# A change to a kernel

A Trainium2 kernel in raw Bass. Each change is traced through the code before it is run; then its result is given, and at the end why.

## The inputs

From the reference program:

~~~python
kernel_name = 'mk_gnn_preln_d1_gnn_r8_5683ff'
_drawn_inputs = setup_inputs
def setup_inputs(seed: int=0):
    np.random.seed(seed)
    _w = jnp.asarray
    def _rec_inputs():
        import jax
        import jax.numpy as jnp
        _gk = jax.random.key(seed)
        x = -8.776e-05 + 1 * jax.random.normal(jax.random.fold_in(_gk, 1), (1250, 512), jnp.float32)
        src = jax.random.randint(jax.random.fold_in(_gk, 2), (40000,), 0, 1250, jnp.int32)
        dst = jnp.minimum((1250 * jax.random.uniform(jax.random.fold_in(_gk, 3), (40000,)) ** 2.0).astype(jnp.int32), 9999)
        _o = jnp.argsort(dst, stable=True)
        src = src[_o]
        dst = dst[_o]
        return (x, src, dst)
    x, src, dst = _rec_inputs()
    def _L0_gnn_setup():
        import jax, jax.numpy as jnp
        import numpy as np
        N_NODES = 1250
        N_EDGES = 20000
        D_FEAT = 512
        OUT_CH = 512
        key = jax.random.key(seed)
        k1, k2, k3, k4 = jax.random.split(key, 4)
        x = jax.random.normal(k1, (N_NODES, D_FEAT), dtype=jnp.float32)
        edge_index = jax.random.randint(k2, (N_EDGES, 2), 0, N_NODES, dtype=jnp.int64)
        W = jax.random.normal(k3, (OUT_CH, 2 * D_FEAT), dtype=jnp.float32) / np.sqrt(2 * D_FEAT)
        b = jax.random.normal(k4, (OUT_CH,), dtype=jnp.float32) * 0.01
        return {'x': x, 'edge_index': edge_index, 'num_local_nodes': N_NODES, 'W': W, 'b': b}
    _L0_gnn_all = _L0_gnn_setup()
    _L0_gnn_in = {k: v for k, v in _L0_gnn_all.items() if k in ('W', 'b')}
    del _L0_gnn_all
    return {'x': x, 'src': src, 'dst': dst, 'L0_gnn_W': _L0_gnn_in['W'], 'L0_gnn_b': _L0_gnn_in['b']}
def setup_inputs(seed=0):
    import zlib
    import numpy as np
    out = dict(_drawn_inputs(seed))
    spreads = {}
    factors = {'L0_gnn_b': 4.142}
    for name, (base, spread) in spreads.items():
        noise = np.random.default_rng([zlib.crc32(name.encode()), seed]).standard_normal(out[name].shape)
        drawn = base * np.exp(spread * noise) if base else spread * noise
        out[name] = jnp.asarray(drawn.astype(out[name].dtype))
    for name, factor in factors.items():
        out[name] = (out[name] * factor).astype(out[name].dtype)
    return out
~~~

## The kernel

This version passes the check below.

~~~python
from contextlib import ExitStack
import concourse.bass as bass
from concourse import mybir
ALU = mybir.AluOpType
ACT = mybir.ActivationFunctionType
F32 = mybir.dt.float32
F16 = mybir.dt.float16
BF16 = mybir.dt.bfloat16
F32R = mybir.dt.float32r
I32 = mybir.dt.int32
P = 128
EPS = 1e-5
GROUP = 2
def bass_gnn_edge_messages(nc, x, src, dst, wt, bias, out):
    N, D = x.shape
    (E,) = src.shape
    KC = D // P
    NB = -(-N // P)
    LAST = N - (NB - 1) * P
    EP = max(p for p in range(1, P + 1) if E % p == 0)
    EC = E // EP
    GS = GROUP * P
    NG = (E + NB * (GS - 1)) // GS
    NT = NG * GROUP
    assert NT <= 512 and EC % NB == 0 and D == 512 and N <= 2048
    FRACTION, BIAS = 23, 127
    NODE_EXP = BIAS - P // 2
    LOW = 10
    B = 8
    BATCHES = EC // B
    RB = 5
    EARLY = 2
    PAIRS = (NB - EARLY) // 2
    BPT = BATCHES // PAIRS
    FIRST = BPT // 4 * 2
    RG = 6
    RM = 4
    WG = 2
    T = 12
    TURNS = NG // T
    GATHER_AHEAD = 2
    EVEN_LAG = 2
    ODD_LAG = 1
    SPLIT_LAG = 2
    SUM_LAG = 3
    ADD_LAG = 4
    assert GROUP == 2 and T % RG == 0 and T % RM == 0 and RG % WG == 0 and NG % WG == 0 and 2 * RM <= 2 * KC
    assert (NB - EARLY) % 2 == 0 and BATCHES % PAIRS == 0 and BPT % RB == 0
    v_rows = nc.dram_tensor("v_rows", [N, D], F32, kind="Internal").ap()
    with ExitStack() as ctx:
        def sb(name, shape, dt):
            return ctx.enter_context(nc.sbuf_tensor(name, shape, dt))
        def sem(name):
            return ctx.enter_context(nc.semaphore(name))
        bank = [ctx.enter_context(nc.psum_tensor(f"bank{i}", [P, 512], F32)) for i in range(8)]
        acc = sb("acc", [P, NB, D], F32)
        w_sb = sb("w_sb", [P, 2 * KC, D], F32)
        b_sb = sb("b_sb", [P, D], F32)
        iota1 = sb("iota1", [P, P], F32)
        iota16 = sb("iota16", [P, NT], F16)
        pcol = sb("pcol", [P, 1], F32)
        ident = sb("ident", [P, P], F32)
        earlier = sb("earlier", [P, P], F32)
        ones = sb("ones", [P, EC], F32)
        zeros = sb("zeros", [EP, P], F16)
        iota_b = sb("iota_b", [P, P, B], F16)
        group_no = sb("group_no", [P, NG], F32)
        eps_col = sb("eps_col", [P, 1], F32)
        src_i = sb("src_i", [EP, EC], I32)
        dst_i = sb("dst_i", [EP, EC], I32)
        tmp_i = sb("tmp_i", [EP, EC], I32)
        dst_1024 = sb("dst_1024", [EP, EC], I32)
        blk_i = sb("blk_i", [EP, EC], I32)
        blk_f = sb("blk_f", [EP, EC], F32)
        node_exp = sb("node_exp", [EP, EC], I32)
        sign = sb("sign", [EP, EC], F32)
        dst_frac = sb("dst_frac", [EP, EC], F32)
        cnt = sb("cnt", [EP, NB], F32)
        pos = sb("pos", [EP, EC], F32)
        pos_i = sb("pos_i", [EP, EC], I32)
        pos_lo = sb("pos_lo", [EP, EC], F16)
        pos_hi = sb("pos_hi", [EP, EC], F32)
        tot_i = sb("tot_i", [P, NB], I32)
        ngr_i = sb("ngr_i", [P, NB], I32)
        ngr = sb("ngr", [P, NB], F32)
        g_end = sb("g_end", [P, NB], F32)
        g_start = sb("g_start", [P, NB], F32)
        off = sb("off", [P, NB], F32)
        gb_f = sb("gb_f", [P, NG], F32)
        gb_i = sb("gb_i", [1, NG], I32)
        end_i = sb("end_i", [1, NB], I32)
        stats = sb("stats", [P, NB, 6], F32)
        mv = sb("mv", [P, NB, 2], F32)
        std = sb("std", [P, NB], F32)
        rstd = sb("rstd", [P, NB], F32)
        nmr = sb("nmr", [P, NB], F32)
        h = sb("h", [P, 2, D], F32)
        hT = sb("hT", [P, 2, D], F32)
        v_out = sb("v_out", [P, 2, D], F32)
        u_f = sb("u_f", [P, 2, D], F32)
        u2 = sb("u2", [P, 2, NB, D], F32R)
        hot_lo = sb("hot_lo", [EP, RB, P, B], F16)
        hot_lo_d = sb("hot_lo_d", [EP, RB, B, P], F16)
        slot_dst = sb("slot_dst", [P, NT], I32)
        node_bits, low_bits, high_bits = (sb(n, [P, NT], I32) for n in ("node_bits", "low_bits", "high_bits"))
        slot_node1 = sb("slot_node1", [P, NT], F32)
        window = sb("window", [P, RG * GROUP], I32)
        ident_r = sb("ident_r", [P, P], F32R)
        hot = sb("hot", [P, RG, GROUP, P], F32R)
        hotT = sb("hotT", [P, 2, GROUP, P], F32R)
        ring = sb("ring", [P, max(RG * GROUP * D * 4, RB * B * NT * 2, 2 * NB * EC * 4) // 4], F32)
        v_t = ring[:, 0:RG * GROUP * D].rearrange("p (r t d) -> p r t d", t=GROUP, d=D)
        msg_high = sb("msg_high", [P, RM, D], F32R)
        msg_low = sb("msg_low", [P, RM, D], F32R)
        pre, msg = w_sb[:, 0:RM, :], w_sb[:, RM:2 * RM, :]
        flat = ring[0:EP, :]
        in_blk, running = (flat[:, n * NB * EC:(n + 1) * NB * EC].rearrange("p (b c) -> p b c", b=NB)
                           for n in range(2))
        hot_hi = flat.bitcast(BF16)[:, 0:RB * B * NT].rearrange("p (m c t) -> p m c t", m=RB, c=B)
        place = bank[0]
        ps_hT, ps_cnt = bank[2], bank[3]
        ps_u, ps_v = bank[4:6], bank[6:8]
        ps_agg, ps_hotT, ps_spread = bank[0:2], bank[2:4], bank[4:8]
        src_in, dst_in, b_in = sem("src_in"), sem("dst_in"), sem("b_in")
        w_in = [sem(f"w_in{i}") for i in range(2)]
        x_in = [sem(f"x_in{i}") for i in range(2)]
        rest_zero = sem("rest_zero")
        first_consts, consts = sem("first_consts"), sem("consts")
        masks = sem("masks")
        dve_step = sem("dve_step")
        counted, summed = sem("counted"), sem("summed")
        mv_ready, std_ready, norm_ready = sem("mv_ready"), sem("std_ready"), sem("norm_ready")
        h_ready, hT_done, hT_ready = sem("h_ready"), sem("hT_done"), sem("hT_ready")
        u_done, v_done = sem("u_done"), sem("v_done")
        u_biased, u_high, u_low = sem("u_biased"), sem("u_high"), sem("u_low")
        v_copied = sem("v_copied")
        v_stored = [sem(f"v_stored{i}") for i in range(2)]
        room = sem("room")
        dst_ready = sem("dst_ready")
        lo_ready, operands_hi, operands_lo = sem("lo_ready"), sem("operands_hi"), sem("operands_lo")
        heads_ready, tables_ready, groups_ready = sem("heads_ready"), sem("tables_ready"), sem("groups_ready")
        window_ready = sem("window_ready")
        v_landed = [[sem(f"v_landed{r}_{t}") for t in range(GROUP)] for r in range(RG)]
        hot_ready, hotT_done, hotT_ready = sem("hot_ready"), sem("hotT_done"), sem("hotT_ready")
        spread = [sem(f"spread{t}") for t in range(GROUP)]
        u_placed, pre_ready = sem("u_placed"), sem("pre_ready")
        msg_ready = [sem(f"msg_ready{t}") for t in range(GROUP)]
        split_ready = sem("split_ready")
        gathers_let = sem("gathers_let")
        summed_groups, added = sem("summed_groups"), sem("added")
        out_stored = sem("out_stored")
        def nth(i, j):
            return i * T + j
        def nth_in_place(i, j):
            return i * (T // RG) + j // RG + 1
        def exists(i, j):
            return not isinstance(i, int) or 0 <= nth(i, j) < NG
        def at_least(i, j, n):
            return not isinstance(i, int) or nth(i, j) >= n
        def turns(eng, step, steps):
            for j in range(T):
                step(0, j)
            with eng.Fori(1, TURNS) as i:
                for j in range(T):
                    step(i, j)
            for k in range(TURNS * T, steps):
                step(k // T, k % T)
        def is_block(g):
            return not isinstance(g, int) or g < NB
        def prepare_turns(eng, block_work, batch, ahead=False, between=None):
            def turn(o):
                for par in range(2):
                    own = range(FIRST) if par == 0 else range(FIRST, BPT)
                    if ahead:
                        block_work(o * 2 + EARLY + par, par, o)
                    for m in own:
                        batch(o * BPT + m, m % RB)
                        if m == own[-1] and not ahead:
                            block_work(o * 2 + EARLY + par, par, o)
            with eng.Fori(0, PAIRS - 1) as o:
                turn(o)
            if between is not None:
                between()
            turn(PAIRS - 1)
        block = ctx.enter_context(nc.Block())
        @block.sync
        def _(sp):
            sp.dma_start(acc[:, 0:EARLY, :], x[0:EARLY * P, :].rearrange("(b p) d -> p b d", p=P)).then_inc(x_in[0], 16)
            sp.dma_start(src_i[:], src.rearrange("(p c) -> p c", p=EP)).then_inc(src_in, 16)
            sp.dma_start(dst_i[:], dst.rearrange("(p c) -> p c", p=EP)).then_inc(dst_in, 16)
            for part in range(2):
                sp.dma_start(w_sb[:, part * KC:(part + 1) * KC, :],
                             wt[part * D:(part + 1) * D, :].rearrange("(c p) o -> p c o", p=P)).then_inc(w_in[part], 16)
            sp.dma_start(acc[:, EARLY:NB - 1, :],
                         x[EARLY * P:(NB - 1) * P, :].rearrange("(b p) d -> p b d", p=P)).then_inc(x_in[1], 16)
            sp.wait_ge(rest_zero, 1)
            sp.dma_start(acc[0:LAST, NB - 1, :], x[(NB - 1) * P:N, :]).then_inc(x_in[1], 16)
            sp.dma_start(b_sb[:], bias.rearrange("(a d) -> a d", a=1).to_broadcast([P, D])).then_inc(b_in, 16)
            for g in range(NB):
                rows = P if g < NB - 1 else LAST
                sp.wait_ge(v_copied, g + 1)
                sp.dma_start(v_rows[g * P:g * P + rows, :], v_out[0:rows, g % 2, :]).then_inc(v_stored[g % 2], 16)
            sp.wait_ge(groups_ready, 2)
            for g in range(NB - 1):
                end = sp.value_load(end_i[0:1, g:g + 1], min_val=1, max_val=NG)
                sp.wait_ge(added, end)
                sp.dma_start(out[g * P:(g + 1) * P, :], acc[:, g, :]).then_inc(out_stored, 16)
            sp.wait_ge(added, NG)
            sp.dma_start(out[(NB - 1) * P:N, :], acc[0:LAST, NB - 1, :]).then_inc(out_stored, 16)
            sp.wait_ge(out_stored, 16 * NB)
        @block.gpsimd
        def _(pool):
            nc.gpsimd.iota(iota1[:], pattern=[[1, P]], base=1, channel_multiplier=0,
                           allow_small_or_imprecise_dtypes=True).then_inc(first_consts, 1)
            nc.gpsimd.iota(pcol[:], pattern=[[1, 1]], base=1, channel_multiplier=1,
                           allow_small_or_imprecise_dtypes=True).then_inc(first_consts, 1)
            nc.gpsimd.memset(acc[:, NB - 1, :], 0.0).then_inc(rest_zero, 1)
            nc.gpsimd.memset(zeros[:], 0.0).then_inc(consts, 1)
            nc.gpsimd.iota(iota16[:], pattern=[[1, NT]], base=0, channel_multiplier=0,
                           allow_small_or_imprecise_dtypes=True).then_inc(consts, 1)
            nc.gpsimd.iota(iota_b[:], pattern=[[1, P], [0, B]], base=0, channel_multiplier=0,
                           allow_small_or_imprecise_dtypes=True).then_inc(consts, 1)
            nc.gpsimd.iota(group_no[:], pattern=[[1, NG]], base=0, channel_multiplier=0,
                           allow_small_or_imprecise_dtypes=True).then_inc(consts, 1)
            for g in range(NB):
                pool.wait_ge(u_high, g + 1)
                nc.gpsimd.tensor_tensor(u2[:, 1, g, :], u_f[:, g % 2, :], u2[:, 0, g, :],
                                        ALU.subtract).then_inc(u_low, 1)
            for par in range(2):
                pool.wait_ge(v_stored[par], 16 * ((NB + 1 - par) // 2))
            pool.wait_ge(window_ready, 1)
            def gather(j, t, **add):
                r = j % RG
                nc.gpsimd.indirect_dma_start(
                    out=v_t[:, r, t, :], out_offset=None, in_=v_rows,
                    in_offset=bass.IndirectOffsetOnAxis(ap=window[:, r * GROUP + t:r * GROUP + t + 1], axis=0),
                    **add).then_inc(v_landed[r][t], 16)
            for j in range(GATHER_AHEAD):
                gather(j, 1)
            def step(i, j):
                pool.wait_ge(u_placed, nth(i, j) + 1)
                pool.sem_inc(gathers_let, 1)
                gather(j, 0, compute_op=ALU.add)
                if exists(i, j + GATHER_AHEAD):
                    if at_least(i, j + GATHER_AHEAD, RG):
                        pool.wait_ge(pre_ready, nth(i, j + GATHER_AHEAD - RG) + 1)
                        pool.sem_inc(gathers_let, 1)
                    gather(j + GATHER_AHEAD, 1)
            turns(pool, step, NG)
        @block.vector
        def _(dve):
            chain = [0]
            def link(ins):
                chain[0] += 1
                ins.then_inc(dve_step, 1)
                dve.wait_ge(dve_step, chain[0])
            def statistics(first, last, part):
                dve.wait_ge(x_in[part], 16 if part == 0 else 32)
                for b in range(first, last):
                    rows = P if b < NB - 1 else LAST
                    ins = nc.vector.bn_stats(stats[0:rows, b, :], acc[0:rows, b, :])
                link(ins)
                for b in range(first, last):
                    rows = P if b < NB - 1 else LAST
                    ins = nc.vector.bn_aggr(mv[0:rows, b, :], stats[0:rows, b, :])
                ins.then_inc(mv_ready, 1)
            def norms(first, last, part):
                dve.wait_ge(std_ready, part + 1)
                link(nc.vector.reciprocal(rstd[:, first:last], std[:, first:last]))
                nc.vector.scalar_tensor_tensor(nmr[:, first:last], mv[:, first:last, 0], -1.0, rstd[:, first:last],
                                               ALU.mult, ALU.mult).then_inc(norm_ready, 1)
            def bias_u(g, par, o):
                dve.wait_ge(u_done, g + 1)
                if o is not None:
                    dve.wait_ge(u_low, g - 1)
                nc.vector.tensor_tensor(u_f[:, par, :], ps_u[par][:], b_sb[:], ALU.add).then_inc(u_biased, 1)
            nc.vector.memset(ones[:], 1.0)
            nc.vector.memset(eps_col[:], EPS)
            nc.vector.memset(mv[:, NB - 1, :], 0.0)
            dve.wait_ge(first_consts, 2)
            nc.vector.tensor_scalar(ident[:], iota1[:], pcol[:], None, ALU.is_equal)
            nc.vector.tensor_scalar(earlier[:], iota1[:], pcol[:], None, ALU.is_gt).then_inc(masks, 1)
            nc.vector.tensor_scalar(ident_r[:], iota1[:], pcol[:], None, ALU.is_equal)
            statistics(0, EARLY, 0)
            dve.wait_ge(src_in, 16)
            nc.vector.tensor_scalar(blk_i[:], src_i[:], 7, None, ALU.arith_shift_right)
            link(nc.vector.tensor_scalar(tmp_i[:], src_i[:], P - 1, FRACTION, ALU.bitwise_and, ALU.logical_shift_left))
            norms(0, EARLY, 0)
            nc.vector.tensor_scalar(node_exp[:], tmp_i[:], float((NODE_EXP + 1) << FRACTION), None, ALU.add)
            link(nc.vector.tensor_copy(blk_f[:], blk_i[:]))
            for b in range(NB):
                last = nc.vector.tensor_scalar(in_blk[:, b, :], blk_f[:], float(b), None, ALU.is_equal)
            link(last)
            for b in range(NB):
                last = nc.vector.tensor_tensor_scan(running[:, b, :], ones[0:EP, 0:EC], in_blk[:, b, :],
                                                    0.0, ALU.mult, ALU.add)
            link(last)
            nc.vector.tensor_copy(cnt[:], running[:, :, EC - 1]).then_inc(counted, 1)
            dve.wait_ge(dst_in, 16)
            nc.vector.tensor_scalar(dst_1024[:], dst_i[:], LOW, None, ALU.arith_shift_right)
            link(nc.vector.tensor_scalar(tmp_i[:], dst_i[:], (1 << LOW) - 1, None, ALU.bitwise_and))
            nc.vector.tensor_scalar(sign[:], dst_1024[:], -2.0, 1.0, ALU.mult, ALU.add)
            link(nc.vector.tensor_scalar(dst_frac[:], tmp_i[:], 2.0 ** -LOW, 1.0, ALU.mult, ALU.add))
            nc.vector.tensor_tensor(dst_frac[:], dst_frac[:], sign[:], ALU.mult).then_inc(dst_ready, 1)
            dve.wait_ge(summed, 1)
            link(nc.vector.tensor_scalar(tot_i[:], ps_cnt[:, 16:16 + NB], float(GS - 1), None, ALU.add))
            link(nc.vector.tensor_scalar(ngr_i[:], tot_i[:], GS.bit_length() - 1, None, ALU.arith_shift_right))
            link(nc.vector.tensor_copy(ngr[:], ngr_i[:]))
            link(nc.vector.tensor_tensor_scan(g_end[:], ones[:, 0:NB], ngr[:], 0.0, ALU.mult, ALU.add))
            link(nc.vector.tensor_tensor(g_start[:], g_end[:], ngr[:], ALU.subtract))
            link(nc.vector.tensor_scalar(off[:], g_start[:], float(GS), -1.0, ALU.mult, ALU.add))
            link(nc.vector.tensor_tensor(off[0:EP, :], off[0:EP, :], ps_cnt[0:EP, 0:NB], ALU.add))
            statistics(EARLY, NB, 1)
            for b in range(NB):
                last = nc.vector.scalar_tensor_tensor(running[:, b, :], running[:, b, :], off[0:EP, b:b + 1],
                                                      in_blk[:, b, :], ALU.add, ALU.mult)
                if b == 0:
                    norms(EARLY, NB, 1)
                    dve.wait_ge(b_in, 16)
                    bias_u(0, 0, None)
            link(last)
            bias_u(1, 1, None)
            link(nc.vector.tensor_reduce(pos[:], running[:].rearrange("p b c -> p c b"),
                                         mybir.AxisListType.X, ALU.add))
            link(nc.vector.tensor_copy(pos_i[:], pos[:]))
            nc.vector.tensor_scalar(blk_i[:], pos_i[:], 7, None, ALU.arith_shift_right)
            link(nc.vector.tensor_scalar(tmp_i[:], pos_i[:], P - 1, None, ALU.bitwise_and))
            nc.vector.tensor_copy(pos_lo[:], tmp_i[:])
            link(nc.vector.tensor_copy(pos_hi[:], blk_i[:]))
            dve.wait_ge(consts, 4)
            def group_blocks():
                link(nc.vector.tensor_scalar(gb_f[:], group_no[:], g_end[:, 0:1], None, ALU.is_ge))
                for b in range(1, NB - 1):
                    link(nc.vector.scalar_tensor_tensor(gb_f[:], group_no[:], g_end[:, b:b + 1], gb_f[:],
                                                        ALU.is_ge, ALU.add))
                nc.vector.tensor_scalar(end_i[:], g_end[0:1, :], 1.0, None, ALU.max).then_inc(groups_ready, 1)
                nc.vector.tensor_copy(gb_i[:], gb_f[0:1, :]).then_inc(groups_ready, 1)
            def batch(m, par):
                dve.wait_ge(room, m + 1)
                cols = bass.ds(m * B, B)
                def over_slots(t):
                    return t[:, cols].rearrange("p (a c) -> p a c", a=1).to_broadcast([EP, P, B])
                nc.vector.tensor_tensor(hot_lo[:, par], iota_b[0:EP], over_slots(pos_lo),
                                        ALU.is_equal).then_inc(lo_ready, 1)
                for c in range(B):
                    col = bass.ds(m * B + c, 1)
                    last = nc.vector.tensor_scalar(hot_hi[:, par, c, :], iota16[0:EP, :], pos_hi[:, col],
                                                   node_exp[:, col].bitcast(F32), ALU.is_equal, ALU.mult)
                last.then_inc(operands_hi, 1)
            prepare_turns(dve, bias_u, batch, between=group_blocks)
            def decode(first, last):
                bits = place[:, first:last].bitcast(I32)
                for field, shift, mask in ((node_bits, FRACTION, 2 * BIAS + 1), (low_bits, FRACTION - LOW, (1 << LOW) - 1),
                                           (high_bits, 31 - LOW, 1 << LOW)):
                    ins = nc.vector.tensor_scalar(field[:, first:last], bits, shift, mask,
                                                  ALU.arith_shift_right, ALU.bitwise_and)
                link(ins)
                nc.vector.tensor_tensor(slot_dst[:, first:last], low_bits[:, first:last], high_bits[:, first:last],
                                        ALU.add).then_inc(heads_ready, 1)
                nc.vector.tensor_scalar(slot_node1[:, first:last], node_bits[:, first:last], -float(NODE_EXP), 0.0,
                                        ALU.add, ALU.max).then_inc(tables_ready, 1)
            dve.wait_ge(room, BATCHES + RB)
            decode(0, RG * GROUP)
            dve.wait_ge(tables_ready, 1)
            def one_hots(i, j):
                if at_least(i, j, RG):
                    dve.wait_ge(summed_groups, nth(i, j - RG) + 1)
                of_slot = slot_node1[:, bass.ds(nth(i, j) * GROUP, GROUP)].rearrange("p (t a) -> p t a", a=1)
                nc.vector.tensor_tensor(hot[:, j % RG], iota1[:].rearrange("p (a n) -> p a n", a=1).to_broadcast([P, GROUP, P]),
                                        of_slot.to_broadcast([P, GROUP, P]), ALU.is_equal).then_inc(hot_ready, 1)
            one_hots(0, 0)
            one_hots(0, 1)
            decode(RG * GROUP, NT)
            dve.wait_ge(tables_ready, 2)
            def step(i, j):
                g = j - ADD_LAG
                if at_least(i, g, 0):
                    b = dve.value_load(gb_i[0:1, bass.ds(nth(i, g), 1)], min_val=0, max_val=NB - 1)
                    dve.wait_ge(summed_groups, nth(i, g) + 1)
                    if at_least(i, g, 1):
                        dve.wait_ge(added, nth(i, g))
                    a = acc[:, bass.ds(b, 1), :].rearrange("p a d -> p (a d)")
                    nc.vector.tensor_tensor(a, a, ps_agg[g % 2][:], ALU.add).then_inc(added, 1)
                if exists(i, j + 2):
                    one_hots(i, j + 2)
                if exists(i, j):
                    dve.wait_ge(v_landed[j % RG][1], 16 * nth_in_place(i, j))
                    dve.wait_ge(spread[1], nth(i, j) + 1)
                    nc.vector.tensor_tensor(pre[:, j % RM, :], v_t[:, j % RG, 1, :], ps_spread[j % 2 * GROUP + 1][:],
                                            ALU.add).then_inc(pre_ready, 1)
                g = j - SPLIT_LAG
                if exists(i, g):
                    dve.wait_ge(msg_ready[1], nth(i, g) + 1)
                    nc.vector.scalar_tensor_tensor(msg_low[:, g % RM, :], pre[:, g % RM, :], 0.0,
                                                   msg_high[:, g % RM, :], ALU.max,
                                                   ALU.subtract).then_inc(split_ready, 1)
            turns(dve, step, NG + ADD_LAG)
        @block.scalar
        def _(act):
            def normalize(g, par):
                nc.scalar.activation(h[:, par, :], acc[:, bass.ds(g, 1), :].rearrange("p a d -> p (a d)"),
                                     ACT.Relu, bias=nmr[:, bass.ds(g, 1)],
                                     scale=rstd[:, bass.ds(g, 1)]).then_inc(h_ready, 1)
            def turned_h(g, par):
                act.wait_ge(hT_done, g + 1)
                nc.scalar.copy(hT[:, par, :], ps_hT[:]).then_inc(hT_ready, 1)
            def parts(g, par, o):
                act.wait_ge(v_done, g + 1)
                if o is not None:
                    act.wait_ge(v_stored[par], 16 * (o + 1))
                nc.scalar.copy(v_out[:, par, :], ps_v[par][:]).then_inc(v_copied, 1)
                act.wait_ge(u_biased, g + 1)
                nc.scalar.copy(u2[:, 0, bass.ds(g, 1), :].rearrange("p a d -> p (a d)"),
                               u_f[:, par, :]).then_inc(u_high, 1)
            act.wait_ge(mv_ready, 1)
            nc.scalar.activation(std[:, 0:EARLY], mv[:, 0:EARLY, 1], ACT.Sqrt, bias=eps_col[:]).then_inc(std_ready, 1)
            act.wait_ge(norm_ready, 1)
            for g in range(EARLY):
                normalize(g, g)
            turned_h(0, 0)
            turned_h(1, 1)
            act.wait_ge(mv_ready, 2)
            nc.scalar.activation(std[:, EARLY:NB], mv[:, EARLY:NB, 1], ACT.Sqrt,
                                 bias=eps_col[:]).then_inc(std_ready, 1)
            act.wait_ge(norm_ready, 2)
            normalize(2, 0)
            normalize(3, 1)
            act.wait_ge(v_done, 1)
            turned_h(2, 0)
            parts(0, 0, None)
            parts(1, 1, None)
            def block_work(g, par, o):
                parts(g, par, o)
                if is_block(g + 1):
                    turned_h(g + 1, 1 - par)
                if is_block(g + 2):
                    normalize(g + 2, par)
            def batch(m, par):
                act.wait_ge(lo_ready, m + 1)
                for c in range(B):
                    ins = nc.scalar.activation(hot_lo_d[:, par, c, :], hot_lo[:, par, :, c], ACT.Copy,
                                               scale=dst_frac[:, bass.ds(m * B + c, 1)])
                ins.then_inc(operands_lo, 1)
            act.wait_ge(dst_ready, 1)
            prepare_turns(act, block_work, batch)
            act.wait_ge(heads_ready, 1)
            nc.scalar.copy(window[:], slot_dst[:, 0:RG * GROUP]).then_inc(window_ready, 1)
            def turned(i, j):
                act.wait_ge(hotT_done, nth(i, j) + 1)
                nc.scalar.copy(hotT[:, j % 2].rearrange("p t n -> p (t n)"),
                               ps_hotT[j % 2][:, 0:GROUP * P]).then_inc(hotT_ready, 1)
            turned(0, 0)
            act.wait_ge(heads_ready, 2)
            def step(i, j):
                if exists(i, j + 1):
                    turned(i, j + 1)
                if exists(i, j):
                    act.wait_ge(spread[0], nth(i, j) + 1)
                    nc.scalar.copy(v_t[:, j % RG, 0, :], ps_spread[j % 2 * GROUP][:]).then_inc(u_placed, 1)
                g = j - ODD_LAG
                if exists(i, g):
                    if not exists(i, j + 1):
                        act.wait_ge(summed_groups, nth(i, g - RM) + 1)
                    act.wait_ge(pre_ready, nth(i, g) + 1)
                    nc.scalar.activation(msg_high[:, g % RM, :], pre[:, g % RM, :], ACT.Relu).then_inc(msg_ready[1], 1)
                g = j - EVEN_LAG
                if exists(i, g):
                    act.wait_ge(v_landed[g % RG][0], 16 * nth_in_place(i, g))
                    nc.scalar.activation(msg[:, g % RM, :], v_t[:, g % RG, 0, :], ACT.Relu).then_inc(msg_ready[0], 1)
                    if g % WG == WG - 1 and exists(i, g + RG):
                        w = (g - WG + 1) % RG * GROUP
                        nc.scalar.copy(window[:, w:w + WG * GROUP],
                                       slot_dst[:, bass.ds(nth(i, g - WG + 1 + RG) * GROUP, WG * GROUP)])
            turns(act, step, NG + EVEN_LAG)
        @block.tensor
        def _(pe):
            def turn_h(g, par):
                pe.wait_ge(h_ready, g + 1)
                for c in range(KC):
                    last = nc.tensor.transpose(ps_hT[:, c * P:(c + 1) * P], h[:, par, c * P:(c + 1) * P], ident[:])
                last.then_inc(hT_done, 1)
            def product(g, par, o, between=None):
                pe.wait_ge(hT_ready, g + 1)
                if o is not None:
                    pe.wait_ge(u_biased, g - 1)
                else:
                    pe.wait_ge(w_in[0], 16)
                for c in range(KC):
                    last = nc.tensor.matmul(ps_u[par][:], hT[:, par, c * P:(c + 1) * P], w_sb[:, c, :],
                                            start=(c == 0), stop=(c == KC - 1))
                last.then_inc(u_done, 1)
                if between is not None:
                    between()
                if o is not None:
                    pe.wait_ge(v_copied, g - 1)
                else:
                    pe.wait_ge(w_in[1], 16)
                for c in range(KC):
                    last = nc.tensor.matmul(ps_v[par][:], hT[:, par, c * P:(c + 1) * P], w_sb[:, KC + c, :],
                                            start=(c == 0), stop=(c == KC - 1))
                last.then_inc(v_done, 1)
            pe.sem_inc(room, RB)
            pe.wait_ge(masks, 1)
            turn_h(0, 0)
            pe.wait_ge(hT_ready, 1)
            turn_h(1, 1)
            def sum_counts():
                pe.wait_ge(counted, 1)
                nc.tensor.matmul(ps_cnt[0:EP, 0:NB], earlier[0:EP, 0:EP], cnt[:], start=True, stop=True)
                nc.tensor.matmul(ps_cnt[:, 16:16 + NB], ones[0:EP, 0:P], cnt[:], start=True, stop=True).then_inc(summed, 1)
            product(0, 0, None, between=sum_counts)
            product(1, 1, None)
            turn_h(2, 0)
            pe.wait_ge(consts, 2)
            nc.tensor.matmul(place[:, 0:NT], zeros[:], iota16[0:EP, :], start=True, stop=False,
                             skip_group_check=True)
            def block_work(g, par, o):
                product(g, par, o)
                if is_block(g + 1):
                    turn_h(g + 1, 1 - par)
            def batch(m, par):
                pe.wait_ge(operands_lo, m + 1)
                pe.wait_ge(operands_hi, m + 1)
                for c in range(B):
                    end = isinstance(m, int) and m == BATCHES - 1 and c == B - 1
                    last = nc.tensor.matmul(place[:, 0:NT], hot_lo_d[:, par, c, :], hot_hi[:, par, c, :],
                                            start=False, stop=end, skip_group_check=True)
                last.then_inc(room, 1)
            prepare_turns(pe, block_work, batch, ahead=True)
            pe.wait_ge(groups_ready, 2)
            pe.wait_ge(u_low, NB)
            def turn_hots(i, j):
                pe.wait_ge(hot_ready, nth(i, j) + 1)
                for t in range(GROUP):
                    last = nc.tensor.matmul(ps_hotT[j % 2][:, t * P:(t + 1) * P], hot[:, j % RG, t, :], ident_r[:],
                                            start=True, stop=True)
                last.then_inc(hotT_done, 1)
            turn_hots(0, 0)
            def step(i, j):
                if exists(i, j + 1):
                    turn_hots(i, j + 1)
                if exists(i, j):
                    b = pe.value_load(gb_i[0:1, bass.ds(nth(i, j), 1)], min_val=0, max_val=NB - 1)
                    pe.wait_ge(hotT_ready, nth(i, j) + 1)
                    if not exists(i, j + 1):
                        pe.wait_ge(pre_ready, nth(i, j) - 1)
                    for t in range(GROUP):
                        for part in range(2):
                            last = nc.tensor.matmul(
                                ps_spread[j % 2 * GROUP + t][:], hotT[:, j % 2, t, :],
                                u2[:, part, bass.ds(b, 1), :].rearrange("p a d -> p (a d)"),
                                start=(part == 0), stop=(part == 1))
                        last.then_inc(spread[t], 1)
                g = j - SUM_LAG
                if at_least(i, g, 0):
                    if not exists(i, j + 1):
                        pe.wait_ge(added, nth(i, g) - 1)
                    pe.wait_ge(split_ready, nth(i, g) + 1)
                    nc.tensor.matmul(ps_agg[g % 2][:], hot[:, g % RG, 1, :], msg_high[:, g % RM, :],
                                     start=True, stop=False)
                    nc.tensor.matmul(ps_agg[g % 2][:], hot[:, g % RG, 1, :], msg_low[:, g % RM, :],
                                     start=False, stop=False)
                    pe.wait_ge(msg_ready[0], nth(i, g) + 1)
                    nc.tensor.matmul(ps_agg[g % 2][:], hot[:, g % RG, 0, :].bitcast(F32), msg[:, g % RM, :],
                                     start=False, stop=True).then_inc(summed_groups, 1)
            turns(pe, step, NG + SUM_LAG)
def kernel(**inputs):
    import numpy as np
    import concourse.bacc as bacc
    from concourse.bass_utils import run_bass_kernel_spmd
    nc = bacc.Bacc("TRN2", target_bir_lowering=False, num_devices=1)
    laid = {
        "x": np.ascontiguousarray(inputs["x"]),
        "src": np.ascontiguousarray(inputs["src"]),
        "dst": np.ascontiguousarray(inputs["dst"]),
        "wt": np.ascontiguousarray(np.asarray(inputs["L0_gnn_W"]).T),
        "bias": np.ascontiguousarray(inputs["L0_gnn_b"]),
    }
    args = {k: nc.dram_tensor(f"in_{k}", a.shape, mybir.dt.from_np(a.dtype), kind="ExternalInput").ap()
            for k, a in laid.items()}
    out = nc.dram_tensor("out_0", laid["x"].shape, F32, kind="ExternalOutput").ap()
    bass_gnn_edge_messages(nc, args["x"], args["src"], args["dst"], args["wt"], args["bias"], out)
    r = run_bass_kernel_spmd(nc, [{f"in_{k}": a for k, a in laid.items()}], core_ids=[0])
    return r.results[0]["out_0"]
~~~

## The check

Each version is built for the chip and then run in the instruction-level simulator with its race detector on. The run must end, and the outputs must be finite and agree with the reference within bounds. A version can fail by a data race, a semaphore race, a deadlock, NaN or inf, wrong values, a read of memory that it has not written, or a refusal by the build. The simulator fills memory that was never written with NaN and refuses most reads of bytes that still belong to an earlier tile.

## Change 1, to the kernel above

~~~diff
--- before.py
+++ after.py
@@ -38,7 +38,7 @@
     WG = 2
     T = 12
     TURNS = NG // T
-    GATHER_AHEAD = 2
+    GATHER_AHEAD = 3
     EVEN_LAG = 2
     ODD_LAG = 1
     SPLIT_LAG = 2
~~~

### Trace

1. The diff has one hunk: `GATHER_AHEAD = 2` becomes 3. It touches only the pool queue's use of that constant: the prologue `for j in range(GATHER_AHEAD): gather(j, 1)` and the part of `step` that issues `gather(j + GATHER_AHEAD, 1)`. Buffers reached are `v_t[:, r, 1, :]`, `window`, `v_rows`; semaphores `v_landed[r][1]`, `pre_ready`, `gathers_let`. No shape or SBUF size changes.

2. Constants: E=40000 gives EP=125, EC=320; N=1250 gives NB=10. NG=(40000+10*255)//256=166, T=12, TURNS=13, with a tail of groups 156 to 165. RG=6. The last `exists(i, j + 3)` is true at group 162, issuing 165. Prologue 0,1,2 plus steps 0 to 162 issuing 3 to 165 covers every group once.

3. Is slot reuse in `v_t` safe? Step n issues the odd half of group n+3 into slot (n+3)%6, last held by group n-3. The pool waits `pre_ready` at nth(i, j+3-6)+1 = n-2, which the vector add of group n-3 raises after reading that slot. At n=3 the wait is for 1, group 0's add. At n=162 it is for 160, group 159's add. The write-after-read on `v_t` closes on that wait.

4. Does `v_landed[r][1]` see two DMAs in flight? The vector queue waits `16 * nth_in_place(i, j)` before the add that raises `pre_ready`; the next gather on that slot starts after it. Each slot and half has its own semaphore, so a count is met only by its own DMA.

5. Can the longer lead deadlock? At step n the pool waits for group n-3's add, which needs `v_landed` for group n-3's odd half (issued at step n-6 or in the prologue) and `spread[1]` of group n-3. Neither needs a later pool instruction. No cycle arises here.

6. Next is the index buffer. A gather reads `window[:, r * GROUP + t:...]`. The initial `nc.scalar.copy(window[:], slot_dst[:, 0:RG * GROUP])` covers groups 0 to 5 and raises `window_ready`. Later refills are made by the scalar queue in `step`, under `if g % WG == WG - 1 and exists(i, g + RG)`, with g=j-2. That copy fills groups g+5 and g+6 and carries no `then_inc` of its own.

7. How, then, is a refill ordered before a gather? Only through a later scalar instruction's increment that the pool waits for. At scalar step m (m odd, so g odd) the order is: `u_placed` copy for group m, high part for m-1, message for m-2, then the refill for groups m+3 and m+4. The next increment usable by the pool is `u_placed` reaching m+2, in step m+1. The Trainium skill, on PSUM, states that the ScalarE queue is strict FIFO.

8. With the old lead, pool step n read group n+2 after `u_placed >= n+1`. Even n: group n+2 comes from refill step m=n-1, ahead of that increment. Odd n: m=n-2, also ahead. Both were ordered.

9. With the lead of 3, pool step n reads group n+3 after `u_placed >= n+1`. Even n: n+3 is m+4, so m=n-1, still ahead of the increment. Odd n: n+3 is m+3, so m=n, and the refill comes after the very increment the pool waited for. Is there another wait?

10. First concrete trip is n=3. The pool waits `u_placed >= 4`, issues `gather(3, 0)`, waits `pre_ready >= 1`, then issues `gather(6, 1)`, reading `window` column 1. Scalar step 3 raises `u_placed` to 4, then waits `pre_ready >= 3` and `v_landed[1][0]`, runs two activations, and only then overwrites columns 0 to 3 with groups 6 and 7. The pool's `pre_ready >= 1` concerns group 0 and implies nothing about the refill. `gathers_let` is never waited for by the scalar engine.

11. So the read and the overwrite of `window` column 1 have no ordering path; the early read takes group 0's indices. A middle trip, n=81, repeats it: group 84's column is refilled in scalar step 81 after `u_placed` 82. The last is n=161, group 164. The tail wait on `summed_groups` adds nothing.

12. Is the even half affected? `gather(j, 0)` at step n reads group n, refilled at step n-3 or n-4, ahead of the waited increment. That half stays ordered.

13. Weighing: slots, counts and progress hold, but every odd step from 3 has an unordered pool read against a scalar write on `window`. Stale indices are valid row numbers, so wrong values could follow, yet the unordered access is met first. A data race is forecast.

Verdict before the run: it fails with a data race (chance of passing: 4 in 100).

### Result

The version failed with a data race.

~~~text
RaceCondition: Single-core race (core 0)
READ(window) without proper synchronization with prior op WRITE(window) which is Activation instruction #378, but this READ is only synchronized with Activation instructions through #375.
Prior Instruction I-3510 : ACT TensorCopy out=[dt.int32@window_set:[[12, 128], [1, 4]]] in=[dt.int32@slot_dst_set+12:[[332, 128], [1, 4]]] 
Current Instruction I-258 :  PL DMACopy out=[dt.float32@ring_set+512:[[6640, 128], [1, 512]]] in=[dt.float32@v_rows_set:[[512, 1250], [1, 512]], dt.int32@window_set+1:[[12, 128], [1, 1]], R[Pool_last_index_256]] queue=qPoolDynamic mode=Copy oob_is_err=True cce_op=AluOpType.bypass single_packet=False ant_dge_precooked=False  update:S[v_landed0_1]+=16
~~~

## Trying a fix

Steps 9 and 10 found this fault. I-258 is the pool's `gather(6, 1)` reading `window` column 1. I-3510, Activation #378, is the uncounted refill of columns 0 to 3. The wait on `u_placed` reaches only Activation #375, so the refill must precede that increment.

~~~diff
--- before.py
+++ after.py
@@ -455,4 +455,12 @@
                 if exists(i, j + 1):
                     turned(i, j + 1)
+                g = j - EVEN_LAG
+                if exists(i, g):
+                    act.wait_ge(v_landed[g % RG][0], 16 * nth_in_place(i, g))
+                    nc.scalar.activation(msg[:, g % RM, :], v_t[:, g % RG, 0, :], ACT.Relu).then_inc(msg_ready[0], 1)
+                    if g % WG == WG - 1 and exists(i, g + RG):
+                        w = (g - WG + 1) % RG * GROUP
+                        nc.scalar.copy(window[:, w:w + WG * GROUP],
+                                       slot_dst[:, bass.ds(nth(i, g - WG + 1 + RG) * GROUP, WG * GROUP)])
                 if exists(i, j):
                     act.wait_ge(spread[0], nth(i, j) + 1)
@@ -464,12 +472,4 @@
                     act.wait_ge(pre_ready, nth(i, g) + 1)
                     nc.scalar.activation(msg_high[:, g % RM, :], pre[:, g % RM, :], ACT.Relu).then_inc(msg_ready[1], 1)
-                g = j - EVEN_LAG
-                if exists(i, g):
-                    act.wait_ge(v_landed[g % RG][0], 16 * nth_in_place(i, g))
-                    nc.scalar.activation(msg[:, g % RM, :], v_t[:, g % RG, 0, :], ACT.Relu).then_inc(msg_ready[0], 1)
-                    if g % WG == WG - 1 and exists(i, g + RG):
-                        w = (g - WG + 1) % RG * GROUP
-                        nc.scalar.copy(window[:, w:w + WG * GROUP],
-                                       slot_dst[:, bass.ds(nth(i, g - WG + 1 + RG) * GROUP, WG * GROUP)])
             turns(act, step, NG + EVEN_LAG)
         @block.tensor
~~~

The refill in odd step m now precedes `u_placed` m+1, which the pool awaits before gathering group m+3. Overwritten indices belong to groups m-3 and m-2: their even halves have landed, and step m-1's `pre_ready` wait covers the odd ones. `msg` reuse stays behind an older sum, known from `hotT_done` or `spread[0]`, also in the tail. Step m waits only for the gather of m-2, already released, so no cycle forms. Hidden ordering at the tail is the remaining risk. Chance of passing: 90 in 100.

The patched version passed the check.

The run confirms that the moved refill is ordered ahead of the gather; the patched version was not run on a chip. It cures the fault and keeps the lead of 3. The price is an overlap: in even steps too, `u_placed` of group m now follows the landing and message of group m-2. A separate increment on the refill, awaited by the pool, was another place. "Step m waits only for the gather of m-2" is too narrow: its `pre_ready` wait also needs group m-1's odd gather.

## Why change 1 failed

The deciding rule is that a write without an increment of its own is ordered for another engine by a waited increment on a later compute instruction or a drain of its queue, not by one ahead of it; the Trainium skill's PSUM page calls that queue strict FIFO for ScalarE. Before the change, each refill had such an increment between it and the gather.

On a chip nothing forces that order: the gather could use group 0's row indices, which are valid, and give finite wrong sums (not run).

The trace in hindsight. The forecast before the run of change 1 was right, and steps 9 and 10 decided it. The recounts hold: NG = 42550 // 256 = 166, tail groups 156 to 165, last unordered case n = 161 with group 164. The result leaves step 13's stale indices undecided, since the message calls the refill prior. The patched version shows that the lead of 3 itself is sound once the refill stands ahead of the awaited increment.

To carry over. When a prefetch distance grows, check the index buffer as well as the data slot: for each parity of the step, find whether the refill stands before or after the increment that the consumer waits for, above all when the refill carries no increment of its own.
